# A change to a kernel

A Trainium2 kernel in raw Bass. Each change is traced through the code before it is run; then its result is given, and at the end why.

## The inputs

From the reference program:

~~~python
kernel_name = 'mk_decoder_postln_d4_seqx_r4_945b3a'
~~~

The reference program's inputs, by name, type and shape:

~~~text
x: float32 [16, 128, 256]
ctx_1024: float32 [16, 128, 256]
L0_attn_qkv_w: float32 [256, 768]
L0_attn_qkv_b: float32 [768]
L0_attn_out_w: float32 [256, 256]
L0_attn_out_b: float32 [256]
L0_attn_proj: float32 [16, 16, 64]
L0_xattn_Wq: float32 [256, 256]
L0_xattn_Wk: float32 [256, 256]
L0_xattn_Wv: float32 [256, 256]
L0_ffn_ln1_w: float32 [256]
L0_ffn_ln1_b: float32 [256]
L0_ffn_in_proj_w: float32 [768, 256]
L0_ffn_in_proj_b: float32 [768]
L0_ffn_out_proj_w: float32 [256, 256]
L0_ffn_out_proj_b: float32 [256]
L0_ffn_ln2_w: float32 [256]
L0_ffn_ln2_b: float32 [256]
L0_ffn_router_w: float32 [8, 256]
L0_ffn_w1: float32 [8, 256, 512]
L0_ffn_w2: float32 [8, 512, 256]
L1_attn_norm_w: float32 [256]
L1_attn_Wq: float32 [256, 256]
L1_attn_Wk: float32 [256, 128]
L1_attn_Wv: float32 [256, 128]
L1_attn_Wo: float32 [256, 256]
L1_attn_gate: float32 []
L1_attn_log_temperature: float32 []
L1_xattn_w: float32 [1, 1, 256]
L1_xattn_u: float32 [1, 1, 256]
L1_ffn_wr: float32 [256]
L1_ffn_br: float32 []
L1_ffn_W1: float32 [8, 256, 1024]
L1_ffn_b1: float32 [8, 1024]
L1_ffn_W2: float32 [8, 1024, 256]
L1_ffn_b2: float32 [8, 256]
L2_attn_qkv_w: float32 [256, 768]
L2_attn_c1: float32 []
L2_attn_c2: float32 []
L2_attn_conv1_w: float32 [4, 1, 3]
L2_attn_gn_g: float32 [4]
L2_attn_gn_b: float32 [4]
L2_attn_conv2_w: float32 [1, 4, 3]
L2_attn_conv2_b: float32 [1]
L2_attn_ch_w1: float32 [256, 64]
L2_attn_ch_b1: float32 [64]
L2_attn_ch_w2: float32 [64, 256]
L2_attn_ch_b2: float32 [256]
L2_attn_proj_w: float32 [256, 256]
L2_attn_proj_b: float32 [256]
L2_xattn_Wq: float32 [256, 256]
L2_xattn_bq: float32 [256]
L2_xattn_Wk: float32 [256, 256]
L2_xattn_bk: float32 [256]
L2_xattn_Wv: float32 [256, 256]
L2_xattn_bv: float32 [256]
L2_xattn_Wo: float32 [256, 256]
L2_xattn_bo: float32 [256]
L2_ffn_router_w: float32 [8, 256]
L2_ffn_router_bias: float32 [8]
L2_ffn_sw1: float32 [256, 512]
L2_ffn_sw3: float32 [256, 512]
L2_ffn_sw2: float32 [512, 256]
L2_ffn_ew1: float32 [8, 256, 256]
L2_ffn_ew2: float32 [8, 256, 256]
L3_attn_in_proj_w: float32 [1024, 256]
L3_attn_conv_w: float32 [512, 1, 4]
L3_attn_conv_b: float32 [512]
L3_attn_x_proj_w: float32 [544, 512]
L3_attn_dt_proj_w: float32 [512, 512]
L3_attn_dt_proj_b: float32 [512]
L3_attn_A_log: float32 [512, 16]
L3_attn_D: float32 [512]
L3_attn_out_proj_w: float32 [256, 512]
L3_ffn_k0: bool [512, 1024]
L3_ffn_k1: bool [1024, 1024]
L3_ffn_k2: bool [1024, 256]
L3_ffn_s0: float32 []
L3_ffn_s1: float32 []
L3_ffn_s2: float32 []
~~~

## The kernel

This version passes the check below. Parts that the changes do not touch are left out, as marked.

~~~python
from contextlib import ExitStack
import concourse.bass as bass
from concourse import mybir
F32 = mybir.dt.float32
BF16 = mybir.dt.bfloat16
F32R = mybir.dt.float32r
I32 = mybir.dt.int32
U8 = mybir.dt.uint8
ALU = mybir.AluOpType
ACT = mybir.ActivationFunctionType
AX_X = mybir.AxisListType.X
P = 128
NB = 4
D = 256
FT = D // P
T = NB * P
# ... lines 17 to 29 left out
TILE_COUNTS = {"l0_ffn_experts": tile_count("l0_ffn_experts", 2), "l1_ffn": tile_count("l1_ffn", 1),
               "l2_ffn": tile_count("l2_ffn", 2)}
# ... lines 32 to 35 left out
    def __init__(self, eng, sem):
        self.eng, self.sem, self.n = eng, sem, 0
    def step(self, ins):
        self.n += 1
        ins.then_inc(self.sem, 1)
    def settle(self):
        self.eng.wait_ge(self.sem, self.n)
# ... lines 43 to 45 left out
class Net:
    def __init__(self, nc, cx, mid, params, cols, consts):
        self.nc, self.cx, self.params, self.cols = nc, cx, params, cols
        def sb(name, shape, dt=F32):
            return cx.enter_context(nc.sbuf_tensor(name, shape, dt))
# ... lines 51 to 68 left out
        self.before = sb("earlier_expert", [P, EXPERTS * EXPERTS])
        self.earlier = sb("earlier_token", [P, P], BF16)
        self.ones = sb("all_ones", [P, P], BF16)
# ... lines 72 to 74 left out
        self.w_room = [sb(f"weights{i}", [P, n]) for i, n in enumerate(cols["room"])]
        self.mid = mid
        self.ctx_room = [mid.enter_context(nc.sbuf_tensor(f"ctx_tokens{i}", [P, NB, D], F32)) for i in range(2)]
# ... lines 78 to 83 left out
        for _ in range(n):
# ... lines 85 to 91 left out
    def scratch(self, sub):
        return lambda name, shape, dt=F32: sub.enter_context(
            self.nc.sbuf_tensor(f"{self.stage}{self.group}_{name}", shape, dt))
    def signals(self, n):
        assert n <= 70
        return self.pool[:n]
# ... lines 98 to 102 left out
        room, at = PLACES[sub]
# ... lines 104 to 112 left out
def transposes(pe, net, src, banks, done, src_ready=None, before=0):
# ... lines 114 to 120 left out
def project(pe, out, w, src, m, start=True, stop=True):
# ... lines 122 to 134 left out
class Finish:
    def __init__(self, net, signals, banks=(0, 1)):
        self.net, self.banks = net, banks
        self.var_ready, self.rstd_ready, self.x_ready, self.xT_in_psum = signals
    def run_dve(self, dve, chain, add, g=0):
        net, nc = self.net, self.net.nc
# ... lines 141 to 155 left out
    def run_act(self, act, g=0):
        net, nc = self.net, self.net.nc
        if g == 0:
            load_table(net, ACT.Sqrt)
        act.wait_ge(self.var_ready, g + 1)
        nc.scalar.activation(net.rstd[:], net.rvar[:], ACT.Sqrt).then_inc(self.rstd_ready, 1)
        if net.turn_next:
            act.wait_ge(self.xT_in_psum, 2 * g + 1)
            nc.scalar.copy(net.xT[:, 0, :], net.banks[self.banks[0]][:]).then_inc(net.xT_taken, 1)
    def run_pe(self, pe, g=0):
        net = self.net
# ... lines 167 to 170 left out
def load_table(net, func, bias=0.0):
    net.table_loads += 1
    at = net.table_loads % 8
# ... lines 174 to 187 left out
    chain(stt(out=room, in0=room, scalar=-10.0 / 3.0, in1=room, op0=ALU.add, op1=ALU.mult))
    chain(stt(out=out, in0=room, scalar=5.0, in1=out, op0=ALU.add, op1=ALU.mult))
    chain(nc.vector.tensor_tensor(room, out, out, ALU.mult))
    chain(stt(out=room, in0=room, scalar=-27.0 / 1024.0, in1=of, op0=ALU.mult, op1=ALU.mult))
    chain(stt(out=out, in0=room, scalar=9.0 / 16.0, in1=out, op0=ALU.add, op1=ALU.mult))
class Norms:
    def __init__(self, net, sb, name, rstd_ready):
        self.net, self.rstd_ready = net, rstd_ready
        self.stats, self.mv = sb(name + "_stats", [P, SEQUENCES, 6]), sb(name + "_mean_var", [P, SEQUENCES, 2])
        self.var, self.rstd, self.room = (sb(name + n, [P, SEQUENCES]) for n in ("_var", "_rstd", "_room"))
    def take(self, chain, n, src):
# ... lines 199 to 212 left out
def slots_act(net, to, src, func, u, own, bias=None):
# ... lines 214 to 217 left out
class Ahead:
    GROUPS_AHEAD = 2
    PIECES = [("k", 0, 0), ("k", 0, 1), ("v", 0, 0), ("v", 0, 1), ("v", 1, 0), ("v", 1, 1), ("k", 1, 0), ("k", 1, 1)]
# ... lines 221 to 224 left out
    def __init__(self, net, sb, signals):
        self.net = net
# ... lines 227 to 232 left out
        net.stage = stage
        self.wq, self.wk, self.wv = (tiles(w[n], FT) for n in ("wq", "wk", "wv"))
    def values(self, g):
        return self.net.v1 if g == 0 else self.v
    def run_pool(self):
        nc = self.net.nc
        nc.gpsimd.memset(self.v[:, :, :, DH], 1.0).then_inc(self.ones_ready, 1)
        nc.gpsimd.memset(self.v[:, :, :, DH + 1:SLOT], 0.0).then_inc(self.ones_ready, 1)
    def run_pe(self, pe):
        net = self.net
# ... lines 243 to 256 left out
        net = self.net
# ... lines 258 to 283 left out
class Heads16:
    SIDE = (5, 6, 7)
    STEPS = SEQUENCES + 5
    def __init__(self, net, sub, signals, masked, scale, first, pieces, by_act, steps=STEPS, fill={}, ahead=None):
        self.STEPS, self.ahead = steps, ahead
        self.fill = fill
        self.net, self.masked, self.scale, self.first, self.pieces = net, masked, scale, first, pieces
# ... lines 291 to 300 left out
        sb = net.scratch(sub)
# ... lines 302 to 307 left out
        self.values = [net.v1, ahead.v if ahead else sb("values_and_one", [P, NB, NH, SLOT])]
# ... lines 309 to 316 left out
    def run_pool(self):
        nc, more = self.net.nc, self.values[1]
        nc.gpsimd.memset(more[:, :, :, DH], 1.0).then_inc(self.ones_ready, 1)
        nc.gpsimd.memset(more[:, :, :, DH + 1:SLOT], 0.0).then_inc(self.ones_ready, 1)
    def shift_at(self, t):
        return t * P + (t % 2) * SHIFT_ROW
    def take_slots(self, to, src, func, u, own, bias=None):
# ... lines 324 to 347 left out
    def run_pe(self, pe, work):
        net, done = self.net, 0
        def do(name):
            n = self.number[name]
            if n >= 3:
                self.wait_taken(pe, n - 3)
            net.keep_running(pe, self.bank(name), self.fill.get(name, 0))
            work(self.bank(name), *name).then_inc(self.filled, 1)
# ... lines 356 to 408 left out
    def run_act(self, act, take, rest=None):
        nc = self.net.nc
        def do(name):
            if self.by_act(name):
                act.wait_ge(self.filled, self.number[name] + 1)
                take(self.bank(name), *name).then_inc(self.taken_act, 1)
        for name in self.first:
            do(name)
        for k in range(self.STEPS):
# ... lines 418 to 427 left out
            if k < SEQUENCES:
# ... lines 429 to 431 left out
                nc.scalar.activation(self.probs[k % 2][:].rearrange("p r t q -> p r (t q)"), self.shifted,
                                     ACT.Exp, scale=self.scale).then_inc(self.exp_ready, 1)
    def run_dve(self, dve, chain, take, rest, between=None):
        net, nc = self.net, self.net.nc
        def do(name):
            if not self.by_act(name):
                dve.wait_ge(self.filled, self.number[name] + 1)
                take(self.bank(name), *name).then_inc(self.taken_dve, 1)
# ... lines 440 to 474 left out
    first = [("v", 0, 0), ("v", 0, 1)] if k == 0 else []
# ... lines 476 to 503 left out
PAD = P + 2
FIRST_UNITS = 4
class Wkv:
    UNITS, PIECES = GROUPS * FT, 4
    def __init__(self, net, sb):
        self.net = net
        self.decay, self.bonus = sb("decay", [P, FT]), sb("bonus", [P, FT])
        self.decays = sb("decays", [P, FT, NB * PAD])
        self.ek, self.ekv = sb("exp_k", [P, NB, PAD]), sb("exp_k_v", [P, NB, PAD])
        self.scans = sb("scans", [P, 4, NB, PAD])
        self.out = sb("quotient", [P, T])
    def begin(self, signals, first, end):
        self.consts_ready, self.zeros_ready, self.ek_ready, self.ekv_ready, self.scanned, self.used, self.out_ready = signals
        self.units = range(first, end)
        self.each = len(self.units) * self.PIECES // SEQUENCES
    def by_seq(self, ap):
        return ap.rearrange("p (b t) -> p b t", b=NB)
# ... lines 521 to 525 left out
    def run_sp(self, sp, n):
        g, f = divmod(n, FT)
        sp.wait_ge(self.out_ready, n - self.units[0] + 1)
        sp.dma_start(self.net.wkv[g][:, f * T:(f + 1) * T], self.out[:]).then_inc(self.net.wkv_stored, 16)
    def consts_act(self, w):
        nc = self.net.nc
        nc.scalar.activation(self.decay[:], w["w"], ACT.Exp).then_inc(self.consts_ready, 1)
        nc.scalar.activation(self.bonus[:], w["u"], ACT.Exp).then_inc(self.consts_ready, 1)
    def room(self, engine, n):
        if n > self.units[0]:
            engine.wait_ge(self.used, n - self.units[0])
        elif n == 0:
            engine.wait_ge(self.zeros_ready, 2)
    def exp_act(self, act, k):
        for n in self.from_step(k):
            g, f = divmod(n, FT)
            self.room(act, n)
            self.net.nc.scalar.activation(self.ek[:, :, 1:P + 1], self.by_seq(self.net.ctxT_all[:, g, f, :]),
                                          ACT.Exp).then_inc(self.ek_ready, 1)
    def zeros_pool(self):
        for buf in (self.ek, self.ekv):
            self.net.nc.gpsimd.memset(buf[:], 0.0).then_inc(self.zeros_ready, 1)
    def product_pool(self, pool, k):
        for n in self.from_step(k):
            g, f = divmod(n, FT)
            pool.wait_ge(self.ek_ready, n - self.units[0] + 1)
            self.room(pool, n)
            self.net.nc.gpsimd.tensor_tensor(self.ekv[:, :, 1:P + 1], self.ek[:, :, 1:P + 1],
                                             self.by_seq(self.net.ctxT_all[:, g, f, :]),
                                             ALU.mult).then_inc(self.ekv_ready, 1)
    def consts_dve(self, dve, chain, w):
        dve.wait_ge(self.consts_ready, 2)
        for f in range(FT):
            chain(self.net.nc.vector.tensor_scalar(self.decays[:, f, :], w["inside"], self.decay[:, f:f + 1],
                                                   None, ALU.mult))
    def scan(self, n, src, k, back):
        data = src[:].rearrange("p b t -> p (b t)")
        mult = self.decays[:, n % FT, :]
        dst = self.scans[:, k, :, :].rearrange("p b t -> p (b t)")
        if back:
            data, mult, dst = data[:, ::-1], mult[:, ::-1], dst[:, ::-1]
        self.net.nc.vector.tensor_tensor_scan(dst, mult, data, 0.0, ALU.mult, ALU.add).then_inc(self.scanned, 1)
    def pieces_dve(self, dve, chain, k):
        for p in range(k * self.each, (k + 1) * self.each):
            n, i = divmod(p, self.PIECES)
            if n < len(self.units):
                self.piece_dve(dve, chain, self.units[n], i)
    def piece_dve(self, dve, chain, n, i):
        nc, f, at = self.net.nc, n % FT, n - self.units[0]
        if i == 0:
            dve.wait_ge(self.ekv_ready, at + 1)
# ... lines 577 to 581 left out
        elif i == 2:
            dve.wait_ge(self.scanned, 4 * (at + 1))
            for k, own in enumerate((self.ekv, self.ek)):
                total = self.scans[:, k, :, 0:P]
                chain.step(nc.vector.scalar_tensor_tensor(out=total, in0=own[:, :, 1:P + 1],
                                                          scalar=self.bonus[:, f:f + 1], in1=total,
                                                          op0=ALU.mult, op1=ALU.add))
            chain.settle()
            for k in range(2):
                total = self.scans[:, k, :, 0:P]
                chain.step(nc.vector.tensor_tensor(total, total, self.scans[:, 2 + k, :, 2:P + 2], ALU.add))
            chain.settle()
            nc.vector.engine_nop().then_inc(self.used, 1)
        else:
            if n:
                dve.wait_ge(self.net.wkv_stored, 16 * n)
            num, den = self.scans[:, 0, :, 0:P], self.scans[:, 1, :, 0:P]
# ... lines 599 to 604 stand in the diff
        self.filled, self.taken_act, self.taken_dve = signals
        self.number = {p: n for n, p in enumerate(order)}
        self.act_upto, self.dve_upto = [], []
        for p in order:
            self.act_upto.append((self.act_upto or [0])[-1] + by_act(p))
            self.dve_upto.append((self.dve_upto or [0])[-1] + (not by_act(p)))
# ... lines 611 to 624 left out
def l0_attn(net, prefetch):
# ... lines 626 to 631 left out
    STEPS = 2 * PAIRS + 7
# ... lines 633 to 637 left out
    def beside(k):
# ... lines 639 to 643 left out
    with ExitStack() as sub:
        sb = net.scratch(sub)
# ... lines 646 to 652 left out
        sig = net.signals(22)
# ... lines 654 to 657 left out
        wkv = net.wkv_sums
# ... lines 659 to 663 left out
        with nc.Block() as block:
            @block.sync
            def _(sp):
                prefetch(sp)
                zeroed = 0
                for n in wkv.units:
                    if zeroed < GROUPS:
                        net.zero_slots(sp, zeroed)
                        zeroed += 1
                    wkv.run_sp(sp, n)
# ... lines 674 to 778 left out
            def _(act):
# ... lines 780 to 799 left out
                for k in range(STEPS):
# ... lines 801 to 811 left out
                    for kind, i in beside(k):
                        if kind in "cx":
                            side.wait_filled(act, (kind, i))
                            dst = contextT[i % 2][:] if kind == "c" else net.xT_all[:, i // 2, :, pair_cols(i)]
                            nc.scalar.copy(dst, side.bank((kind, i)).rearrange("p (f n) -> p f n", f=FT)).then_inc(
# ... lines 817 to 873 left out
            def _(pool):
# ... lines 875 to 879 left out
                for k in range(STEPS):
                    wkv.product_pool(pool, k)
                    if k < SEQUENCES:
                        bias(k)
                    g, b = divmod(k - 7, NB)
# ... lines 885 to 888 left out
    net.end_sublayer()
def l0_xattn(net, prefetch):
    nc = net.nc
# ... lines 892 to 898 stand in the diff
                if n >= NB:
                    dve.wait_ge(added, n - NB + 1)
        heads = Heads(net, sub, sig[:14], False, DH ** -0.5, FIRST_PIECES, project_beside,
# ... lines 902 to 909 stand in the diff
            def _(sp):
                prefetch(sp)
# ... lines 912 to 921 stand in the diff
                pe.wait_ge(net.ready["l0_xattn"], 16)
                def work(out, kind, g, i):
                    if kind == "k":
                        return project(pe, out, wk, net.ctxT_all[:, g, :, :], i)
                    if kind == "q":
                        return project(pe, out, wq, net.xT_all[:, g, :, :], i)
                    for b in (2 * i, 2 * i + 1):
                        mm = project_tokens(pe, out[:, (b % 2) * D:(b % 2 + 1) * D], net.ctxT_all[:, g, :, :], b, wv)
                    return mm
                heads.run_pe(pe, work)
            @block.scalar
# ... lines 933 to 947 stand in the diff
                def take(src, kind, g, i):
                    return nc.vector.tensor_scalar(heads.v_heads(g, i),
# ... lines 950 to 956 stand in the diff
                        norms.take(chain, n, net.x_all[:, n, :])
                        if n % NB == NB - 1:
                            norms.root(chain, n // NB)
                dve.wait_ge(net.ready["l0_xattn"], 16)
                heads.run_dve(dve, chain, take, rest)
                dve.wait_ge(x_ready, last)
                for n in range(last, SEQUENCES):
                    norms.normalise(nc.vector, dve.wait_ge, n, net.x_all[:, n, :], net.x_all[:, n, :], x_ready)
            @block.gpsimd
# ... lines 966 to 972 stand in the diff
                    if n > NB:
                        norms.normalise(nc.gpsimd, pool.wait_ge, n - 5, net.x_all[:, n - 5, :],
                                        net.x_all[:, n - 5, :], x_ready)
# ... lines 976 to 978 left out
def l0_ffn_attention(net, prefetch):
# ... lines 980 to 982 left out
    with ExitStack() as sub:
        sig = net.signals(26)
        h_root, h_ready, xb_ready, x1_ready, base_ready, rstd_ready, x_ready, dve_steps = sig[14:22]
        shifted_ready, weighed = sig[22:24]
        router = tiles(net.weights("l0_ffn_experts")["router"], FT)
# ... lines 988 to 995 left out
        first = [("h", 0, 0), ("h", 0, 1)] + FIRST_PIECES + [("h", 1, 0), ("h", 1, 1)]
        heads = Heads16(net, sub, sig[:14], True, DH ** -0.5, first, pieces,
                        lambda name: name[0] in "kq" or name[0] in "hcx" and name[2] == 0, ROUTED_STEPS)
        sb = net.scratch(sub)
        mx, total = sb("logit_max", [P, SEQUENCES]), sb("exp_sum", [P, SEQUENCES])
# ... lines 1001 to 1003 left out
        before, after = Norms(net, sb, "h", h_root), Norms(net, sb, "x", rstd_ready)
# ... lines 1005 to 1007 left out
        with nc.Block() as block:
            @block.sync
            def _(sp):
                prefetch(sp)
                sp.wait_ge(table_ready, 1)
                load_first_tiles(sp, net, "l0_ffn_experts")
            @block.tensor
            def _(pe):
# ... lines 1016 to 1020 left out
                def work(out, kind, g, i):
# ... lines 1022 to 1034 left out
                    if kind == "logits":
                        if g == 0:
                            pe.wait_ge(net.ready["l0_ffn_experts"], 16)
# ... lines 1038 to 1052 left out
            def _(act):
                load_table(net, ACT.Exp)
                act.wait_ge(net.ready["l0_ffn_attention"], 16)
                def take(src, kind, g, i):
# ... lines 1057 to 1065 left out
                def rest(k):
                    for g in routed_in(k - 1, "shift"):
                        act.wait_ge(shifted_ready, g + 1)
                        nc.scalar.activation(prob[:], prob[:], ACT.Exp).then_inc(weighed, 1)
                heads.run_act(act, take, rest)
            @block.vector
            def _(dve):
                chain = Chain(dve, dve_steps)
                def take(src, kind, g, i):
# ... lines 1075 to 1112 left out
                def place(g):
                    heads.wait_taken(dve, heads.number["count", g, 0])
                    route.slots_dve(chain, of_group(g))
                    if g == GROUPS - 1:
                        route.table_dve(chain)
                        nc.vector.engine_nop().then_inc(table_ready, 1)
# ... lines 1119 to 1123 left out
                def rest(k):
# ... lines 1125 to 1129 left out
                    if b == 2 and 1 <= g <= GROUPS:
                        dve.wait_ge(heads.taken_dve, heads.dve_upto[heads.number["y", g - 1, 1]])
                        nc.vector.engine_nop().then_inc(x1_ready, 1)
# ... lines 1133 to 1192 left out
def ranks_dve(net, chain, key, greater, equal):
# ... lines 1194 to 1196 left out
    own = key.unsqueeze(3).broadcast_to(shape)
# ... lines 1198 to 1212 left out
class Routing:
    def __init__(self, net, sb, name, top_k):
        self.net, self.top_k, self.cols = net, top_k, EXPERT_COLS[name]
# ... lines 1216 to 1230 left out
        self.expert, self.first, self.row = (sb(n, [P, self.tiles]) for n in ("tile_expert", "tile_first", "tile_row"))
# ... lines 1232 to 1235 left out
    def begin(self, signals):
        self.mask_ready, self.slots_ready = signals
        self.rounds = {}
# ... lines 1239 to 1248 left out
    def count_pe(self, pe, bank, of):
        pe.wait_ge(self.mask_ready, self.round(of))
        m, ones, r = of.stop - of.start, self.net.ones[:], self.round(of)
# ... lines 1252 to 1255 left out
        out, before = from_tile(self.sofar[:, r - 1, :], 0)
        pe.matmul(out, ones, before, start=True, stop=False)
# ... lines 1258 to 1262 left out
    def take_dve(self, bank, of):
        nc, m = self.net.nc, of.stop - of.start
        ins = nc.vector.tensor_tensor(self.rank[:, of, :],
# ... lines 1266 to 1295 left out
        net, nc = self.net, self.net.nc
# ... lines 1297 to 1319 left out
        net, nc = self.net, self.net.nc
# ... lines 1321 to 1332 left out
    room = net.xT_all[:].rearrange("p g f t -> p (g f t)")
# ... lines 1334 to 1342 left out
def load_first_tiles(sp, net, name):
    route, params, cols = net.routing, net.params[name + "_experts"], EXPERT_COLS[name]
    rooms = first_weights(net, name)
# ... lines 1346 to 1349 left out
    at = place_of(0)
# ... lines 1351 to 1359 left out
    for t, room in enumerate(first_rows(net, name)):
        sp.dma_start(room, net.slots_dram[bass.ds(at_row[t], route.tile), :].rearrange(
            "(j p) d -> p j d", p=P)).then_inc(net.rows_ahead[t], 16)
    if biases is None:
        at = place_of(1)
        sp.dma_start(rooms[1][0], params[:, bass.ds(at, n)]).then_inc(net.behind_rows, 16)
    else:
        sp.dma_start(both[:, n // 2:], params[:, n // 2:][:, bass.ds(at, n // 2)]).then_inc(net.behind_rows, 16)
class Sparse:
    XT, HIDDEN, OUT = (0, 1), (2, 3, 4, 7), (5, 6)
    def __init__(self, net, sub, name, signals, routing, n_hidden, func, rooms, scale=None, bias=False):
        top_k = routing.top_k
        self.net, self.name, self.top_k, self.n, self.func = net, name, top_k, n_hidden, func
        self.rooms, self.x_rooms, self.scale, self.bias = rooms, min(rooms, 4) if TILE_ROWS[name] > P else rooms, scale, bias
        self.tiles, self.tile = TILE_COUNTS[name], TILE_ROWS[name]
        self.first, self.rows_ahead = first_weights(net, name), first_rows(net, name)
# ... lines 1376 to 1382 left out
        at = 10 + self.y_rooms
# ... lines 1384 to 1390 left out
        sb = net.scratch(sub)
        self.xt = [sb(f"tile_x{i}", [P, self.blocks, D]) for i in range(self.x_rooms)]
        room = sb("tile_weights", [P, rooms * self.cols])
# ... lines 1394 to 1401 left out
        room, both = self.w[self.room_of(t)], 2 * self.n * D
# ... lines 1403 to 1419 left out
    def run_sp(self, sp, at_tile={}):
        net = self.net
# ... lines 1422 to 1429 left out
        def load_w(t):
            if t < len(self.first):
                return
            if t >= len(self.first) + self.rooms:
                sp.wait_ge(self.out_in_psum, t - self.rooms + 1)
                if self.bias:
                    sp.wait_ge(self.out_ready, t - self.rooms + 1)
# ... lines 1437 to 1447 left out
        for t in range(self.tiles):
# ... lines 1449 to 1451 left out
            sp.wait_ge(self.out_ready, t + 1)
# ... lines 1453 to 1459 left out
    def run_pe(self, pe):
        net, units = self.net, self.n // self.per_bank
# ... lines 1462 to 1475 left out
        def hidden(t):
# ... lines 1477 to 1482 left out
            else:
                pe.wait_ge(self.w_loaded[self.room_of(t)], 16 * ((t - len(self.first)) // self.rooms + 1))
# ... lines 1485 to 1492 left out
        def out(t):
            pe.wait_ge(self.hidden_ready, units * (t + 1))
            if t >= 2:
                pe.wait_ge(self.out_ready, t - 1)
# ... lines 1497 to 1511 left out
    def run_act(self, act):
        net, units, per = self.net, self.n // self.per_bank, self.per_bank
        for t in range(self.tiles):
            for u in range(units):
                unit = t * units + u
                act.wait_ge(self.hidden_in_psum, unit + 1)
                bank = net.banks[self.HIDDEN[unit % len(self.HIDDEN)]]
                if self.bias:
                    for i, m in enumerate(range(per * u, per * (u + 1))):
                        ins = net.nc.scalar.activation(self.hidden[t % 2][:, m, :],
                                                       bank[:, i * self.tile:(i + 1) * self.tile], self.func,
                                                       bias=self.b1(t, m))
                else:
                    ins = net.nc.scalar.activation(
# ... lines 1526 to 1532 stand in the diff
            bank = net.banks[self.XT[t % 2]]
            if self.scale is None:
                nc.vector.tensor_copy(self.xT[t % 2][:].rearrange("p f n -> p (f n)"),
# ... lines 1536 to 1539 left out
                                            self.scale[0][:, f:f + 1], self.scale[1][:, f:f + 1], ALU.mult,
                                            ALU.add).then_inc(self.xT_ready, 1)
        take_xT(0)
        take_xT(1)
# ... lines 1544 to 1549 stand in the diff
            if t >= self.y_rooms:
                dve.wait_ge(self.stored[t % self.y_rooms], 16 * (t // self.y_rooms))
            bank = net.banks[self.OUT[t % 2]][:, 0:self.blocks * D].rearrange("p (j d) -> p j d", j=self.blocks)
            if self.bias:
                ins = nc.vector.tensor_tensor(y, bank,
# ... lines 1555 to 1557 left out
            ins.then_inc(self.out_ready, 1)
class Arrival:
    def __init__(self, net, slot_no, weight, rows):
        self.net, self.slot_no, self.weight, self.rows = net, slot_no, weight, rows
        net.first_landed += 16 * len(slot_no)
        self.first_landed = net.first_landed
        for g in range(1, GROUPS):
            net.rows_landed[g] += 16 * NB * len(slot_no)
        self.landed = list(net.rows_landed)
    def run_pool(self, hold):
        net, nc = self.net, self.net.nc
# ... lines 1569 to 1589 left out
class Homes:
    def __init__(self, net):
        self.net = net
        room = net.ctx_room[1][:].rearrange("p b d -> p (b d)")
        self.slot_no = [room[:, k * SEQUENCES:(k + 1) * SEQUENCES].bitcast(I32) for k in range(2)]
        self.weight = [room[:, k * SEQUENCES:(k + 1) * SEQUENCES] for k in range(2, 4)]
        at = 4 * SEQUENCES
# ... lines 1597 to 1605 left out
        for k, src in enumerate(sources):
# ... lines 1607 to 1615 left out
    def take_dve(self, dve, chain, bank, done):
# ... lines 1617 to 1619 left out
        for k in range(2):
            chain.step(nc.vector.tensor_copy(self.slot_no[k], self.numbers[:, k * SEQUENCES:(k + 1) * SEQUENCES]))
            chain.step(nc.vector.tensor_copy(self.weight[k],
                                             bank[:, (k + 2) * SEQUENCES:(k + 3) * SEQUENCES]))
        chain.settle()
def l0_ffn_experts(net, prefetch):
    nc = net.nc
    w = net.weights("l0_ffn_experts")
    with ExitStack() as sub:
        dve_steps, spread_ready, brought = net.signals(40)[37:]
# ... lines 1630 to 1643 stand in the diff
                pe.wait_ge(dve_steps, 8)
# ... lines 1645 to 1650 stand in the diff
            def _(dve):
                chain = Chain(dve, dve_steps)
# ... lines 1653 to 1659 stand in the diff
class Turns:
    LN2, LN1, NEW, RMS = slice(0, 4), slice(4, 8), slice(8, 12), slice(12, 16)
    ORDER = [-4, -3] + list(range(GROUPS + 2))
    EPS_RMS = 1e-6
    def __init__(self, net, sb, rstd_ready):
        self.net, self.rstd_ready = net, rstd_ready
        rounds = len(self.ORDER)
        self.stats = sb("turn_stats", [P, rounds, 4 * NB, 6])
        self.mv = sb("turn_mean_var", [P, rounds, 4 * NB, 2])
        self.var, self.rstd, self.room, self.shift = (sb("turn_" + n, [P, rounds, 4 * NB])
                                                      for n in ("var", "rstd", "room", "shift"))
# ... lines 1671 to 1677 left out
    def take(self, chain, i, kind, b, src):
        chain.step(self.net.nc.vector.bn_stats(self.stats[:, self.ORDER.index(i), kind.start + b, :], src))
    def roots(self, chain, i):
# ... lines 1681 to 1695 left out
        chain(nc.vector.scalar_tensor_tensor(out=self.shift[:, r, of], in0=mean[:, of], scalar=-1.0,
                                             in1=self.rstd[:, r, of], op0=ALU.mult, op1=ALU.mult))
# ... lines 1698 to 1700 left out
        nc.vector.engine_nop().then_inc(self.rstd_ready, 1)
# ... lines 1702 to 1707 left out
def l1_attn(net, prefetch):
    nc = net.nc
    w = net.weights("l1_attn")
    wq, wkv, wo = (tiles(w[n], FT) for n in ("wq", "wkv", "wo"))
    with ExitStack() as sub:
        sb = net.scratch(sub)
        temp = sb("temperature", [P, 1])
        squares = sb("squares", [P, NB, 6, HD])
        length, inverse, room = (sb(n, [P, NB, 6]) for n in ("square_sum", "inverse_length", "root_room"))
# ... lines 1717 to 1747 left out
        with nc.Block() as block:
            @block.sync
            def _(sp):
                prefetch(sp)
                for g in range(GROUPS):
                    sp.wait_ge(qkv_in_psum, NB * (g + 1))
                    sp.wait_ge(net.wkv_stored, 16 * GROUPS * FT)
                    sp.dma_start(net.xT_all[:, g, :, :].rearrange("p f t -> p (f t)"),
                                 net.wkv[g]).then_inc(wkv_loaded[g], 16)
                sp.wait_ge(table_ready, 1)
                load_first_tiles(sp, net, "l1_ffn")
            @block.tensor
            def _(pe):
# ... lines 1761 to 1772 left out
                def qkv(g):
                    pe.wait_ge(hT_ready, 2 * (g + 1))
                    for b in range(NB):
# ... lines 1776 to 1779 left out
                        project_tokens(pe, bank[:, D:2 * D], net.xT_all[:, g, :, :], b, wkv).then_inc(qkv_in_psum, 1)
# ... lines 1781 to 1975 left out
            def _(dve):
# ... lines 1977 to 2034 left out
                def second(g):
# ... lines 2036 to 2129 left out
def l1_ffn(net, prefetch):
    nc = net.nc
    with ExitStack() as sub:
        experts = Sparse(net, sub, "l1_ffn", net.signals(24), net.routing, 8, ACT.Relu, rooms=4, bias=True)
        with nc.Block() as block:
            @block.sync
            def _(sp):
                experts.run_sp(sp, {8: prefetch, 14: lambda sp: net.load_weights(sp, "l2_xattn")})
                experts.wait_stored(sp)
            @block.tensor
            def _(pe):
                experts.run_pe(pe)
            @block.scalar
            def _(act):
                experts.run_act(act)
            @block.vector
            def _(dve):
                experts.run_dve(dve)
# ... lines 2148 to 2150 left out
def l2_attn(net, prefetch):
# ... lines 2152 to 2156 left out
    with ExitStack() as sub:
        sb = net.scratch(sub)
# ... lines 2159 to 2170 left out
        total = sb("exp_sum", [SEQUENCES, 1])
# ... lines 2172 to 2192 left out
            def _(sp):
                prefetch(sp)
# ... lines 2195 to 2212 left out
                def values(g):
                    for m in range(FT):
                        if g:
                            pe.wait_ge(vT_ready, NB * FT * (g - 1) + NB * (m + 1))
                        else:
                            pe.wait_ge(ahead.v_taken, 4)
                        project(pe, net.banks[V[m]][:], wv, net.xT_all[:, g, :, :], m).then_inc(v_in_psum, 1)
# ... lines 2220 to 2490 left out
        sig = net.signals(19)
        def made(kind, g, i):
            return g == 0 or kind in "kv" and g < Ahead.GROUPS_AHEAD
        xb_ready, rstd_ready, x_ready, dve_steps, rows_in_psum = sig[14:]
        heads = Heads16(net, sub, sig[:14], False, DH ** -0.5, [],
                        lambda k: output_beside(k) + [p for p in project_beside(k) if not made(*p)],
                        lambda name: name[0] in "kq" or name[0] in "cx" and name[2] == 0,
                        fill={("max", 15): 8}, ahead=net.ahead)
# ... lines 2499 to 2504 left out
            def _(sp):
                prefetch(sp)
# ... lines 2507 to 2582 left out
            def _(pool):
                pool.wait_ge(net.ready["l2_xattn"], 16)
                for g in range(GROUPS):
                    x = x_all[:, NB * g:NB * (g + 1), :]
                    nc.gpsimd.tensor_tensor(x, x, w["bo"].unsqueeze(1).broadcast_to([P, NB, D]),
                                            ALU.add).then_inc(xb_ready, 1)
                for n in range(last):
                    norms.normalise(nc.gpsimd, pool.wait_ge, n, x_all[:, n, :], x_all[:, n, :], x_ready)
# ... lines 2591 to 2624 left out
            def _(sp):
                prefetch(sp)
                sp.wait_ge(table_ready, 1)
                experts.run_sp(sp)
                experts.wait_stored(sp)
# ... lines 2630 to 2740 left out
            def _(pool):
                route.scatter_pool(pool, net.x_all, every)
    net.end_sublayer()
DI, STATES, TAPS = 512, 16, 4
# ... lines 2745 to 2810 left out
    def __init__(self, high, low):
        self.high, self.low = high, low
        self.each = (high, low)
def l3_decoder(net, prefetch):
# ... lines 2815 to 2842 left out
    with ExitStack() as sub:
# ... lines 2844 to 2896 left out
        def tile(layer, g, m):
            return 16 * g + m if layer == 0 else 16 * g + 8 + m
# ... lines 2899 to 2915 left out
        def by_seq(ap):
            return ap.rearrange("p (b t) -> p b t", b=NB)
# ... lines 2918 to 2929 left out
        with nc.Block() as block:
# ... lines 2931 to 3530 left out
            def _(pool):
# ... lines 3532 to 3538 left out
                def step(g, m):
                    pool.wait_ge(log_ready, g + 1)
                    pool.wait_ge(positive_ready, DT_ * g + m + 1)
                    if g:
                        pool.wait_ge(decay_ready, 2 * ((g - 1) * UNITS + STATES * (m // 2 + 1)))
                    tt(dt[:, m, :], ex[:, m, :], positive[:, m, :], ALU.add).then_inc(dt_ready, 1)
# ... lines 3545 to 3549 left out
                def rest(g, k):
                    pool.wait_ge(taken, number["bc", g, 0] + 1)
                    pool.wait_ge(part_ready, 2 * g + k + 1)
                    if k:
                        pool.wait_ge(rest_ready, 2 * g + 1)
                        pool.wait_ge(c_stored, 16 * (g + 1))
                    tt(bc_rest[1 - k], bc_rest[k], bc[g % 2][0:rows_, :] if k == 0 else part[:],
                       ALU.subtract).then_inc(rest_ready, 1)
# ... lines 3558 to 3681 left out
def decoder(nc, x, ctx, out, params, cols, consts):
    with ExitStack() as cx:
# ... lines 3684 to 3688 left out
        zeros_ready = cx.enter_context(nc.semaphore("zeros_ready"))
# ... lines 3690 to 3701 left out
        net.first_weights = cx.enter_context(nc.semaphore("first_tiles_weights"))
# ... lines 3703 to 3706 left out
        net.wkv_stored = cx.enter_context(nc.semaphore("wkv_stored"))
# ... lines 3708 to 3710 left out
        between = [nc.dram_tensor(f"stream{i}", x.shape, F32).ap() for i in range(2)]
        net.wkv = nc.dram_tensor("context_quotients", [GROUPS, P, FT * T], F32).ap()
# ... lines 3713 to 3751 left out
        def start():
            with nc.Block() as block:
                @block.sync
                def _(sp):
# ... lines 3756 to 3759 left out
                    for g in range(2, GROUPS):
                        sp.wait_ge(ctxT_in_psum, 2 * g - 2)
                        sp.dma_start(net.ctx_room[g % 2][:], ctx_g[g]).then_inc(net.ctx_ready[g % 2], 16)
# ... lines 3763 to 3773 left out
                def _(pool):
                    nc.gpsimd.memset(net.zeros[:], 0.0).then_inc(zeros_ready, 1)
                    for buf in net.negmax:
                        nc.gpsimd.memset(buf[:], 0.0)
                    nc.gpsimd.memset(net.v1[:], 0.0)
                    nc.gpsimd.drain()
                    nc.gpsimd.memset(net.v1[:, :, :, DH], 1.0)
# ... lines 3781 to 3793 left out
                def _(act):
                    for g in range(2):
                        act.dma_start(net.ctx_room[g][:], ctx_g[g]).then_inc(net.ctx_ready[g], 16)
# ... lines 3797 to 3804 left out
                def _(dve):
                    for g in range(GROUPS):
                        net.use(g)
                        at = 4 * (g % 2)
                        dve.wait_ge(ctxT_in_psum, 2 * g + 2)
                        nc.vector.tensor_copy(net.ctxT[:, 1, :], net.banks[at + 1][:]).then_inc(taken_dve, 1)
                        dve.wait_ge(xT_in_psum, 2 * g + 2)
                        nc.vector.tensor_copy(net.xT[:, 1, :], net.banks[at + 3][:]).then_inc(taken_dve, 1)
            net.end_sublayer()
        def run(names):
            for name in names:
# ... lines 3816 to 3818 left out
                def prefetch(sp):
# ... lines 3820 to 3827 left out
                    if following == "l3_xattn" and g == 0:
                        sp.dma_start(net.ctx_room[0][:], ctx_g[0]).then_inc(net.ctx_ready[0], 16)
# ... lines 3830 to 3836 left out
        def routing(scope, name, top_k):
            net.routing = Routing(net, lambda n, shape, dt=F32: scope.enter_context(
                nc.sbuf_tensor(f"{name}_route_{n}", shape, dt)), name, top_k)
        with ExitStack() as early:
# ... lines 3841 to 3846 left out
            with ExitStack() as first:
                net.wkv_sums = Wkv(net, lambda name, shape: first.enter_context(nc.sbuf_tensor(name, shape, F32)))
                run(SUBLAYERS[:2])
            with ExitStack() as first:
                net.normed_all = first.enter_context(nc.sbuf_tensor("normed", [P, SEQUENCES, D], F32))
# ... lines 3852 to 3860 left out
            def _(sp):
                sp.wait_ge(out_stored, 16 * GROUPS)
# ... lines 3863 to 3870 left out
def column(v):
    return v.reshape(-1, P).T
# ... lines 3873 to 3897 left out
def parameters(i):
# ... lines 3899 to 3903 left out
    out = {
        "l0_attn": [
            ("wqk", rows(i["L0_attn_qkv_w"][:, :2 * D])), ("wv", rows(i["L0_attn_qkv_w"][:, 2 * D:])),
            ("wo", rows(i["L0_attn_out_w"])), ("bqk", column(i["L0_attn_qkv_b"][:2 * D])),
            ("bv", spread(i["L0_attn_qkv_b"][2 * D:])), ("bo", spread(i["L0_attn_out_b"])),
            ("proj", proj.transpose(1, 0, 2).reshape(P, -1)),
            ("w", column(i["L1_xattn_w"].reshape(-1))), ("u", column(i["L1_xattn_u"].reshape(-1))),
            ("inside", np.tile(np.pad(np.ones(P, np.float32), 1), (P, NB)))],
        "l0_xattn": [
            ("wq", rows(side_by_side(i["L0_xattn_Wq"].T))), ("wk", rows(side_by_side(i["L0_xattn_Wk"].T))),
            ("wv", rows(i["L0_xattn_Wv"].T)),
            ("one_rows", column(slots(np.zeros(D, np.float32), 1.0))), ("own", own_rows())],
    }
    i0 = {k[len("L0_ffn_"):]: v for k, v in i.items() if k.startswith("L0_ffn_")}
    w0, b0 = i0["in_proj_w"], i0["in_proj_b"]
    out["l0_ffn_attention"] = [
        ("wq", rows(side_by_side(w0[:D].T))), ("wk", rows(side_by_side(w0[D:2 * D].T))), ("wv", rows(w0[2 * D:].T)),
        ("wo", rows(i0["out_proj_w"].T)), ("bq", column(slots(b0[:D]))), ("bk", column(slots(b0[D:2 * D], 1.0))), ("own", own_rows()),
        ("bv", spread(b0[2 * D:])), ("bo", spread(i0["out_proj_b"])),
# ... lines 3923 to 3929 stand in the diff
        ("wq", rows(wq)), ("wkv", rows(np.concatenate([i["L1_attn_Wk"], i["L1_attn_Wv"]], axis=1))),
        ("wo", rows(i["L1_attn_Wo"])), ("norm_w", column(i["L1_attn_norm_w"])),
        ("gate", spread(i["L1_attn_gate"])), ("log_temperature", spread(i["L1_attn_log_temperature"]))]
# ... lines 3933 to 3935 left out
    def down(a):
        full = np.zeros((P, a.shape[1]), np.float32)
# ... lines 3938 to 3973 left out
def kernel(**inputs):
# ... lines 3975 to 3981 left out
    def dram(name, a):
        a = np.ascontiguousarray(a)
        arrays[name] = a
        return nc.dram_tensor(name, a.shape, mybir.dt.from_np(a.dtype), kind="ExternalInput").ap()
    pieces = parameters(inputs)
    experts = expert_parameters(inputs)
# ... lines 3988 to 4012 left out
~~~

## The check

Each version is built for the chip and then run in the instruction-level simulator with its race detector on. The run must end, and the outputs must be finite and agree with the reference within bounds. A version can fail by a data race, a semaphore race, a deadlock, NaN or inf, wrong values, a read of memory that it has not written, or a refusal by the build. The simulator fills memory that was never written with NaN and refuses most reads of bytes that still belong to an earlier tile.

## Change 1, to the kernel above

~~~diff
--- before.py
+++ after.py
@@ -599,6 +599,98 @@
             chain(nc.vector.reciprocal(den, den))
             nc.vector.tensor_tensor(self.by_seq(self.out[:]), num, den, ALU.mult).then_inc(self.out_ready, 1)
             dve.wait_ge(self.out_ready, at + 1)
+class LateWkv:
+    PIECES = 8
+    def __init__(self, net, sb, signals, units):
+        self.net, self.units = net, units
+        (self.consts_ready, self.zeros_ready, self.ek_ready, self.ekv_ready, self.scanned, self.used,
+         self.out_ready) = signals
+        old = net.normed_all[:].rearrange("p s d -> p (s d)")
+        first, second = (room[:].rearrange("p b d -> p (b d)") for room in net.ctx_room)
+        self.rooms = old[:, 0:len(units) * NB * PAD].rearrange("p (u b t) -> p u b t", u=len(units), b=NB)
+        at = len(units) * NB * PAD
+        self.decays = old[:, at:at + FT * NB * PAD].rearrange("p (f n) -> p f n", f=FT)
+        at += FT * NB * PAD
+        self.ekv = old[:, at:at + NB * PAD].rearrange("p (b t) -> p b t", b=NB)
+        at += NB * PAD
+        self.decay, self.bonus = old[:, at:at + FT], old[:, at + FT:at + 2 * FT]
+        self.scans = [sb(f"scan{k}", [P, NB, PAD])[:] for k in range(3)]
+        self.scans.append(first[:, 0:NB * PAD].rearrange("p (b t) -> p b t", b=NB))
+        self.out = second[:, NB * D - T:]
+    def by_seq(self, ap):
+        return ap.rearrange("p (b t) -> p b t", b=NB)
+    def ek(self, at):
+        return self.rooms[:, at, :, :]
+    def values(self, n):
+        g, f = divmod(n, FT)
+        return self.by_seq(self.net.ctxT_all[:, g, f, :])
+    def exp_act(self, act, w):
+        nc = self.net.nc
+        act.wait_ge(self.net.ready["l0_ffn_experts"], 16)
+        nc.scalar.activation(self.decay, w["w"], ACT.Exp).then_inc(self.consts_ready, 1)
+        nc.scalar.activation(self.bonus, w["u"], ACT.Exp).then_inc(self.consts_ready, 1)
+        for at, n in enumerate(self.units):
+            nc.scalar.activation(self.ek(at)[:, :, 1:P + 1], self.values(n), ACT.Exp).then_inc(self.ek_ready, 1)
+    def run_pool(self, pool):
+        nc = self.net.nc
+        nc.gpsimd.memset(self.ekv, 0.0).then_inc(self.zeros_ready, 1)
+        nc.gpsimd.memset(self.rooms[:, :, :, 0:PAD:PAD - 1], 0.0).then_inc(self.zeros_ready, 1)
+        pool.wait_ge(self.zeros_ready, 2)
+        for at, n in enumerate(self.units):
+            pool.wait_ge(self.ek_ready, at + 1)
+            if at:
+                pool.wait_ge(self.used, at)
+            nc.gpsimd.tensor_tensor(self.ekv[:, :, 1:P + 1], self.ek(at)[:, :, 1:P + 1], self.values(n),
+                                    ALU.mult).then_inc(self.ekv_ready, 1)
+    def consts_dve(self, dve, chain, w):
+        dve.wait_ge(self.consts_ready, 2)
+        for f in range(FT):
+            chain(self.net.nc.vector.tensor_scalar(self.decays[:, f, :], w["inside"], self.decay[:, f:f + 1],
+                                                   None, ALU.mult))
+    def scan(self, n, src, k, back):
+        data = src.rearrange("p b t -> p (b t)")
+        mult = self.decays[:, n % FT, :]
+        dst = self.scans[k].rearrange("p b t -> p (b t)")
+        if back:
+            data, mult, dst = data[:, ::-1], mult[:, ::-1], dst[:, ::-1]
+        self.net.nc.vector.tensor_tensor_scan(dst, mult, data, 0.0, ALU.mult, ALU.add).then_inc(self.scanned, 1)
+    def piece_dve(self, dve, chain, p):
+        nc = self.net.nc
+        at, i = divmod(p, self.PIECES)
+        if at >= len(self.units):
+            return
+        n = self.units[at]
+        f, ek = n % FT, self.ek(at)
+        if i == 0:
+            dve.wait_ge(self.ekv_ready, at + 1)
+        if i < 4:
+            self.scan(n, ek if i % 2 else self.ekv, i, i >= 2)
+        elif i == 4:
+            dve.wait_ge(self.scanned, 4 * (at + 1))
+            for k, own in enumerate((self.ekv, ek)):
+                total = self.scans[k][:, :, 0:P]
+                chain.step(nc.vector.scalar_tensor_tensor(out=total, in0=own[:, :, 1:P + 1],
+                                                          scalar=self.bonus[:, f:f + 1], in1=total,
+                                                          op0=ALU.mult, op1=ALU.add))
+        elif i == 5:
+            chain.settle()
+            nc.vector.engine_nop().then_inc(self.used, 1)
+            for k in range(2):
+                total = self.scans[k][:, :, 0:P]
+                chain.step(nc.vector.tensor_tensor(total, total, self.scans[2 + k][:, :, 2:P + 2], ALU.add))
+        elif i == 6:
+            chain.settle()
+            chain.step(nc.vector.reciprocal(self.scans[1][:, 0:2, 0:P], self.scans[1][:, 0:2, 0:P]))
+        else:
+            chain(nc.vector.reciprocal(self.scans[1][:, 2:NB, 0:P], self.scans[1][:, 2:NB, 0:P]))
+            dve.wait_ge(self.net.wkv_stored, 16 * n)
+            nc.vector.tensor_tensor(self.by_seq(self.out), self.scans[0][:, :, 0:P], self.scans[1][:, :, 0:P],
+                                    ALU.mult).then_inc(self.out_ready, 1)
+            dve.wait_ge(self.out_ready, at + 1)
+    def store_sp(self, sp, at):
+        g, f = divmod(self.units[at], FT)
+        sp.wait_ge(self.out_ready, at + 1)
+        sp.dma_start(self.net.wkv[g][:, f * T:(f + 1) * T], self.out).then_inc(self.net.wkv_stored, 16)
 class Pieces:
     def __init__(self, net, banks, signals, order, by_act):
         self.net, self.banks, self.by_act = net, banks, by_act
@@ -892,7 +984,7 @@
     w = net.weights("l0_xattn")
     wq, wk, wv = (tiles(w[n], FT) for n in ("wq", "wk", "wv"))
     with ExitStack() as sub:
-        sig = net.signals(25)
+        sig = net.signals(18)
         added, rstd_ready, x_ready, dve_steps = sig[14:18]
         class Heads(Heads16):
             def free_context(self, dve, n):
@@ -902,8 +994,6 @@
                       lambda name: name[0] in "kq",
                       fill={("max", 12): 8, ("max", 14): 16, ("max", 15): 4})
         norms = Norms(net, net.scratch(sub), "x", rstd_ready)
-        wkv = net.wkv_sums
-        wkv.begin(sig[18:], FIRST_UNITS, wkv.UNITS)
         last = NB * (GROUPS - 1)
         with nc.Block() as block:
             @block.sync
@@ -912,10 +1002,7 @@
                 def store(g):
                     sp.wait_ge(x_ready, NB * (g + 1))
                     net.store_group(sp, g)
-                units = list(wkv.units)
                 for g in range(GROUPS):
-                    for n in units[:2] if g == 0 else units[g + 1:g + 2]:
-                        wkv.run_sp(sp, n)
                     store(g)
             @block.tensor
             def _(pe):
@@ -933,15 +1020,11 @@
             def _(act):
                 load_table(net, ACT.Exp)
                 act.wait_ge(net.ready["l0_xattn"], 16)
-                wkv.exp_act(act, 0)
                 def take(src, kind, g, i):
                     if kind == "k":
                         return heads.take_slots(heads.kT[g % 2], src, ACT.Relu, i, w["own"], w["one_rows"])
                     return heads.take_slots(heads.qT[g % 2], src, ACT.Relu, i, w["own"])
-                def rest(k):
-                    if k:
-                        wkv.exp_act(act, k)
-                heads.run_act(act, take, rest)
+                heads.run_act(act, take)
             @block.vector
             def _(dve):
                 chain = Chain(dve, dve_steps)
@@ -950,7 +1033,6 @@
                                                    src.rearrange("p (b h d) -> p b h d", b=2, h=NH),
                                                    0.0, None, ALU.max)
                 def rest(k):
-                    wkv.pieces_dve(dve, chain, k)
                     n = k - 2
                     if 0 <= n < SEQUENCES:
                         dve.wait_ge(added, n + 1)
@@ -966,7 +1048,6 @@
             def _(pool):
                 heads.run_pool()
                 for n in range(SEQUENCES):
-                    wkv.product_pool(pool, n)
                     pool.wait_ge(heads.context_ready, n + 1)
                     x = net.x_all[:, n, :]
                     nc.gpsimd.tensor_tensor(x, x, heads.context[:, n % NB, :], ALU.add).then_inc(added, 1)
@@ -1526,7 +1607,7 @@
                         self.hidden[t % 2][:, per * u:per * (u + 1), :].rearrange("p m n -> p (m n)"),
                         bank[:, 0:per * self.tile], self.func)
                 ins.then_inc(self.hidden_ready, 1)
-    def run_dve(self, dve):
+    def run_dve(self, dve, between=None):
         net, nc = self.net, self.net.nc
         def take_xT(t):
             dve.wait_ge(self.xT_in_psum, t + 1)
@@ -1544,6 +1625,8 @@
         for t in range(self.tiles):
             if t + 2 < self.tiles:
                 take_xT(t + 2)
+            if between:
+                between(t)
             dve.wait_ge(self.out_in_psum, t + 1)
             y = self.y[t % self.y_rooms]
             y = y if self.blocks == 1 else y[:]
@@ -1630,14 +1713,24 @@
         experts = Sparse(net, sub, "l0_ffn_experts", net.signals(26), net.routing, 4, ACT.Gelu, rooms=6,
                          scale=(w["ln2_w"], w["ln2_b"]))
         homes, route = Homes(net), net.routing
+        late = LateWkv(net, net.scratch(sub), net.signals(48)[41:], range(FIRST_UNITS, Wkv.UNITS))
         BROUGHT = net.banks[experts.OUT[0]]
         beside = {5 + 3 * g: lambda sp, g=g: net.store_across(sp, g) for g in range(GROUPS)}
         beside[18], beside[24] = prefetch, net.load_groups
+        stores = {late.PIECES * (at + 1) + 2: at for at in range(len(late.units))}
+        def at_tile(t):
+            def do(sp):
+                if t in beside:
+                    beside[t](sp)
+                if t in stores:
+                    late.store_sp(sp, stores[t])
+            return do
         with nc.Block() as block:
             @block.sync
             def _(sp):
-                experts.run_sp(sp, beside)
+                experts.run_sp(sp, {t: at_tile(t) for t in [*beside, *stores]})
                 experts.wait_stored(sp)
+                sp.wait_ge(net.wkv_stored, 16 * Wkv.UNITS)
             @block.tensor
             def _(pe):
                 homes.bring_pe(pe, BROUGHT, spread_ready, brought)
@@ -1645,6 +1738,7 @@
                 experts.run_pe(pe)
             @block.scalar
             def _(act):
+                late.exp_act(act, w)
                 load_table(net, ACT.Gelu)
                 experts.run_act(act)
             @block.vector
@@ -1653,7 +1747,15 @@
                 homes.spread_dve(chain, [a[:] for a in route.slot + route.weight], spread_ready)
                 homes.take_dve(dve, chain, BROUGHT, brought)
                 nc.vector.engine_nop().then_inc(dve_steps, 1)
-                experts.run_dve(dve)
+                def between(t):
+                    if t == 0:
+                        late.consts_dve(dve, chain, w)
+                    else:
+                        late.piece_dve(dve, chain, t - 1)
+                experts.run_dve(dve, between)
+            @block.gpsimd
+            def _(pool):
+                late.run_pool(pool)
     net.homes = homes
     net.end_sublayer()
 Q_HEADS, KV_HEADS, HD = 4, 2, 64
@@ -3923,7 +4025,9 @@
         ("ln1_w", column(i0["ln1_w"])), ("ln1_b", column(i0["ln1_b"])),
         ("ln2_w", column(i0["ln2_w"])), ("ln2_b", column(i0["ln2_b"]))]
     out["l0_ffn_experts"] = [("router", rows(i0["router_w"].T)), ("ln2_w", column(i0["ln2_w"])),
-                             ("ln2_b", column(i0["ln2_b"]))]
+                             ("ln2_b", column(i0["ln2_b"])),
+                             ("w", column(i["L1_xattn_w"].reshape(-1))), ("u", column(i["L1_xattn_u"].reshape(-1))),
+                             ("inside", np.tile(np.pad(np.ones(P, np.float32), 1), (P, NB)))]
     order = [0, 2, 1, 3]
     wq = i["L1_attn_Wq"].reshape(D, Q_HEADS, HD)[:, order].reshape(D, D)
     out["l1_attn"] = [
~~~

### Trace

1. Hunks in order.
- `LateWkv`: new class over `net.normed_all`, both `ctx_room` tiles and three new `scan{k}` tensors, with seven semaphores.
- `l0_xattn`: signals drop from 25 to 18. Every `wkv` call on SP, ACT, DVE and Pool is removed, and `run_act` loses `rest`.
- `Sparse.run_dve`: gains a `between(t)` hook after `take_xT(t + 2)`.
- `l0_ffn_experts`: creates `late`, a store schedule on SP, a final `wkv_stored` wait, `exp_act` on ACT, pieces on DVE through `chain`, and a Pool body.
- `parameters`: adds `w`, `u` and `inside` to that sublayer.

2. Do the views fit? With four groups (the `units[g + 1:g + 2]` slicing and `FIRST_UNITS = 4` of 8 units agree), `normed_all` has 16 × 256 = 4096 floats per partition. `rooms` takes 4 × 4 × 130 = 2080, `decays` 1040 (to 3120), `ekv` 520 (to 3640), `decay` and `bonus` 4 (to 3644). The fourth scan takes 520 of 1024 in `ctx_room[0]`. `out` takes columns 512 to 1023 of `ctx_room[1]`. The views fit. `Homes` fills `ctx_room[1]` from column 0 with 64 columns and more in lines left out, so its far edge is not visible. The last readers of `normed_all` and the homes of `first_rows` are also left out.

3. Signals: `signals(48)[41:]` gives indices 41 to 47, seven names. `Sparse` has 0 to 25 and the homes' three have 37 to 39. There is no overlap, and 48 is under the assert's 70.

4. Removed code in `l0_xattn`. The waits that go are `room`, `ekv_ready`, `scanned` and `wkv_stored`; all served the moved units. `added`, `context_ready` and `x_ready` stay. `run_act` declares `rest=None`; its use of it is left out. Units 0 to 3 still run in `l0_attn`, leaving `wkv_stored` at 64.

5. Stores and pieces. Piece p runs at t = p + 1, so unit 0 spans t = 1 to 8 and unit 3 ends at t = 32. Stores fall at SP tiles 10, 18, 26 and 34. Could SP and DVE block each other? SP reaches tile 10 after `sp.wait_ge(self.out_ready, t + 1)` for tile 9, so DVE has already issued piece 7 of t = 8. Unit 1's piece 7 at t = 16 waits for 16 × 5 = 80, supplied by the store at tile 10. The cycle is absent, provided there are at least 35 tiles; that count is in left-out lines.

6. Pool: `ekv` and the edge columns are zeroed, then `zeros_ready` 2 is awaited. ACT writes only columns 1 to 128 of each `ek`, and the strided memset writes columns 0 and 129, so their bytes differ. Pool's product for unit at ≥ 1 waits `used`. DVE's first scan waits `ekv_ready`, after Pool has passed `ek_ready` and its zeros. Each read has its writer.

7. Does `chain` really order the DVE pieces? Its code is:
`self.n += 1`, `ins.then_inc(self.sem, 1)` and `self.eng.wait_ge(self.sem, self.n)`.
The experts block creates `chain = Chain(dve, dve_steps)`, runs `homes.spread_dve` and `homes.take_dve`, then issues `nc.vector.engine_nop().then_inc(dve_steps, 1)`. That nop raises `dve_steps` directly, without `chain.step`. Let chain.n be N at that point; the semaphore becomes N + 1. Formerly nothing used the chain afterwards, so the difference was harmless. PE's `pe.wait_ge(dve_steps, 8)` is a separate wait on the early value.

8. The late pieces now use this same chain. In `consts_dve`, the first `tensor_scalar` makes n = N + 1 and waits for N + 1, which the nop alone supplies. The second waits for N + 2, met by the nop and the first. From here every settle leaves the newest step unconfirmed.

9. Run unit 0. Piece 0 reads `decays[:, 0, :]`: the wait for N + 2 does cover the first constant, so that read is ordered. Piece 4 (t = 5) steps two `scalar_tensor_tensor`, k = 0 and k = 1, giving n = N + 4. Piece 5 (t = 6) settles on N + 4. The value N + 4 is reached by the nop, the two constants and the k = 0 step. The k = 1 write of `scans[1]` is not covered, yet the k = 1 add reads and rewrites `scans[1]`.

10. Could other waits between t = 5 and t = 6 cover it? DVE waits there on `out_in_psum` 6 and `xT_in_psum` 9. Output buffers return to PE through `pe.wait_ge(self.out_ready, t - 1)`, so `out(5)` needs out_ready 4, increments from before piece 4. For tile 8's transpose, `XT` has two banks, so the buffer needed was emptied by `take_xT(6)` at t = 4. Neither printed path includes the k = 1 step, though the transpose waits themselves are left out.

11. Piece 7 needs no such argument. Piece 6 steps the reciprocal of sequences 0 to 1, n = N + 7. Piece 7 calls `chain(nc.vector.reciprocal(self.scans[1][:, 2:NB, 0:P], ...))`: n = N + 8, and the wait is met when piece 6's reciprocal has finished, since the nop supplies one count. `dve.wait_ge(self.net.wkv_stored, 16 * n)` is for 64, from stores of `l0_attn`, and says nothing of this reciprocal. The `tensor_tensor` then reads `self.scans[1][:, :, 0:P]`, including the sequences whose reciprocal is still in flight.

12. Does the engine's own order save it? The Trainium skill's VectorE page states that the pipeline drain does not make a same-engine read after write safe, and that a semaphore (or an intervening DVE op) is needed; it measured stale tails on consecutive operations. Here the reader directly follows the writer with only a wait between, and no wait covers the write. The access pair is unordered on every schedule and in every unit.

13. Remaining places. The offset does not spoil `used`: the `ekv` reader is k = 0, which piece 5's settle covers, and all scans are covered by `scanned`. `w["inside"]` is read by DVE after `consts_ready`, which ACT raises after `ready` 16. Operands are in SBUF for Pool, so no PSUM rule is touched. The room growth from 524 more parameter columns cannot be totalled from the printed lines.

14. Weighing: the stray count on `dve_steps` leaves dependent vector operations on `scans[1]` unordered, first at pieces 4 to 5 and unavoidably at piece 7. Space, tile count and `normed_all` lifetime remain unprinted but show no fault. The forecast is a data race on `scans[1]`.

Verdict before the run: it fails with a data race (chance of passing: 7 in 100).

### Result

The version failed with a data race.

~~~text
RaceCondition: Single-core race (core 0)
READ(l0_ffn_experts0_scan1) without proper synchronization with prior op WRITE(l0_ffn_experts0_scan1) which is DVE instruction #838, but this READ is only synchronized with DVE instructions through #837.
Prior Instruction I-8965 : DVE TensorScalarPtr out=[dt.float32@l0_ffn_experts0_scan1_set:[[520, 128], [130, 4], [1, 128]]] in=[dt.float32@normed_set+1:[[4096, 128], [130, 4], [1, 128]], dt.float32@normed_set+3642:[[4096, 128], [1, 1]], dt.float32@l0_ffn_experts0_scan1_set:[[520, 128], [130, 4], [1, 128]]] op0=AluOpType.mult reverse0=False op1=AluOpType.add reverse1=False apply_transpose=False is_tensor_scalar_addr=False is_scalar_tensor_tensor=True is_tensor_tensor_scan=False negate_second_output=False  update:S[signal37]++1
Current Instruction I-8975 : DVE TensorTensor out=[dt.float32@l0_ffn_experts0_scan1_set:[[520, 128], [130, 4], [1, 128]]] in=[dt.float32@l0_ffn_experts0_scan1_set:[[520, 128], [130, 4], [1, 128]], dt.float32@ctx_tokens0_set+2:[[1024, 128], [130, 4], [1, 128]]] op=AluOpType.add  update:S[signal37]++1
~~~

## Trying a fix

Steps 7 to 10 found it: the uncounted increment of `dve_steps` (signal37) lets piece 5 settle one short, so I-8975 reads `scan1` synchronized only through #837, while I-8965 is #838. The nop must be counted by `chain`; that also mends piece 7.

~~~diff
--- before.py
+++ after.py
@@ -1747,5 +1747,5 @@
                 homes.spread_dve(chain, [a[:] for a in route.slot + route.weight], spread_ready)
                 homes.take_dve(dve, chain, BROUGHT, brought)
-                nc.vector.engine_nop().then_inc(dve_steps, 1)
+                chain(nc.vector.engine_nop())
                 def between(t):
                     if t == 0:
~~~

The semaphore still rises by one at the nop, so PE's wait for 8 keeps its value, while `chain.n` now matches it and every later settle covers its newest step. No space or semaphore is added. The remaining risk is a fault hidden behind this one: reuse of `normed_all` or `ctx_room` in left-out lines, or a tile count that omits a store. A pass is likely. Chance of passing: 86 in 100.

The patched version passed the check.

The run confirms that counting the nop removes the reported race and that no further fault stops the check; the patched version was not run on a chip. The patch cures the fault and keeps the whole change. `chain(...)` also settles on the nop before DVE goes on, which is slightly more order than the count needs: at the same line, `chain.step(nc.vector.engine_nop())` would count it and leave the wait to the next settle.

## Why change 1 failed

The deciding rule is that, where only a chain's count orders a read after a write by one of its steps, its wait must cover that step's increment, and a count that one earlier uncounted increment has already helped to meet no longer covers the newest step. It comes from the code's counting and the message.

Before the change the stray nop was harmless because the chain was not used after it.

For a chip this is unclear. The Trainium skill says DRAIN does not order a same-engine read after write, but an intervening DVE op removed the measured staleness, and other DVE work stands between the reported pair. Piece 7's closer pair was not run in the failing version.

The trace in hindsight. The forecast was right, and steps 7 to 9 decided it. Two lists are short. Step 4 leaves out the removed waits on `ek_ready` and `out_ready`, which also served only the moved units. Step 10 leaves out the printed `dve.wait_ge(self.stored[t % self.y_rooms], 16 * (t // self.y_rooms))`; at t = 5 it can only wait for the store of tile 4 or an earlier one, written before piece 4, so the step's conclusion stands.

The trace passed over a further read of the same kind: piece 6's settle at N + 6 is met without piece 5's k = 1 add, whose output piece 6's reciprocal reads. Piece 7's pair, in steps 11 and 12, follows from the same count but was not reached in the failing version, since the simulator stopped first. In the patched version the settles cover all of these reads. Its pass settles, in the simulator, the doubts over tile count, the lifetime of `normed_all`, the far edge of `Homes` and the room for the added parameter columns, which steps 2, 5, 13 and 14 left to unprinted lines; step 10 left the transpose waits to unprinted lines as well.

To carry over. When a change reuses a counting helper such as `Chain` after its semaphore was also raised outside `step`, recount semaphore against `n`: one stray increment leaves the newest step uncovered by every later settle.
